# Target attention: queries spread into the padded operand by GpSimd copies, softmax normalised on VectorE before the probability transpose

A Trainium2 kernel in raw Bass, reviewed for correctness before it was run.

## The reference

~~~python
import numpy as np
import jax
import jax.numpy as jnp
def _softmax(x, axis=-1):
    return jax.nn.softmax(x, axis=axis)
def _gelu(x):
    return jax.nn.gelu(x, approximate=True)
def _silu(x):
    return jax.nn.silu(x)
def _sigmoid(x):
    return jax.nn.sigmoid(x)
def _layernorm(x, axis=-1, eps=1e-05):
    m = jnp.mean(x, axis=axis, keepdims=True)
    v = jnp.var(x, axis=axis, keepdims=True)
    return (x - m) / jnp.sqrt(v + eps)
def _scatter_add(tgt, idx, src, axis=0):
    return tgt.at[idx].add(src)
def _segment_sum(src, seg, n):
    return jax.ops.segment_sum(src, seg, n)
kernel_name = 'mk_rec_standalone_d1_rec_r8_dde62c'
def setup_inputs(seed: int=0):
    np.random.seed(seed)
    _w = jnp.asarray
    def _rec_inputs():
        import jax
        import jax.numpy as jnp
        _rk = jax.random.key(seed)
        r_target_item = -9.80646e-05 + 1.00041 * jax.random.normal(jax.random.fold_in(_rk, 1), (2048, 128), jnp.float32)
        r_history_sequence = -9.97791e-05 + 0.999858 * jax.random.normal(jax.random.fold_in(_rk, 2), (2048, 200, 128), jnp.float32)
        r_mask = jax.random.randint(jax.random.fold_in(_rk, 3), (2048, 200), 0, 2, jnp.int32)
        return (r_target_item, r_history_sequence, r_mask)
    r_target_item, r_history_sequence, r_mask = _rec_inputs()
    def _L0_rec_setup():
        import jax, jax.numpy as jnp
        import numpy as np
        B, S, D = (512, 200, 128)
        A, H = (128, 4)
        HD = A // H
        SCALE = HD ** 0.5
        NEG = -1000000000.0
        key = jax.random.key(seed)
        ks = jax.random.split(key, 7)
        return {'target_item': jax.random.normal(ks[0], (B, D), dtype=jnp.float32), 'history_sequence': jax.random.normal(ks[1], (B, S, D), dtype=jnp.float32), 'mask': jax.random.randint(ks[2], (B, S), 0, 2, dtype=jnp.int32), 'W_q': jax.random.normal(ks[3], (D, A), dtype=jnp.float32) / np.sqrt(D), 'W_k': jax.random.normal(ks[4], (D, A), dtype=jnp.float32) / np.sqrt(D), 'W_v': jax.random.normal(ks[5], (D, A), dtype=jnp.float32) / np.sqrt(D), 'W_o': jax.random.normal(ks[6], (A, D), dtype=jnp.float32) / np.sqrt(A)}
    _L0_rec_all = _L0_rec_setup()
    _L0_rec_in = {k: v for k, v in _L0_rec_all.items() if k in ('W_q', 'W_k', 'W_v', 'W_o')}
    del _L0_rec_all
    return {'r_target_item': r_target_item, 'r_history_sequence': r_history_sequence, 'r_mask': r_mask, 'L0_rec_W_q': _L0_rec_in['W_q'], 'L0_rec_W_k': _L0_rec_in['W_k'], 'L0_rec_W_v': _L0_rec_in['W_v'], 'L0_rec_W_o': _L0_rec_in['W_o']}
def reference(r_target_item, r_history_sequence, r_mask, L0_rec_W_q, L0_rec_W_k, L0_rec_W_v, L0_rec_W_o):
    import jax
    import jax.numpy as jnp
    def _L0_rec_ref(target_item, history_sequence, mask, W_q, W_k, W_v, W_o):
        import jax, jax.numpy as jnp
        import numpy as np
        B, S, D = (512, 200, 128)
        A, H = (128, 4)
        HD = A // H
        SCALE = HD ** 0.5
        NEG = -1000000000.0
        b = target_item.shape[0]
        q = (target_item @ W_q).reshape(b, H, HD)
        k = (history_sequence @ W_k).reshape(b, S, H, HD)
        v = (history_sequence @ W_v).reshape(b, S, H, HD)
        scores = jnp.einsum('bhd,bshd->bhs', q, k) / SCALE
        scores = jnp.where(mask[:, None, :] == 0, NEG, scores)
        attn = jax.nn.softmax(scores, axis=-1)
        out = jnp.einsum('bhs,bshd->bhd', attn, v).reshape(b, A)
        return out @ W_o
    y = _L0_rec_ref(r_target_item, r_history_sequence, r_mask, L0_rec_W_q, L0_rec_W_k, L0_rec_W_v, L0_rec_W_o)
    return y
_drawn_inputs = setup_inputs
def setup_inputs(seed=0):
    import zlib
    import numpy as np
    out = dict(_drawn_inputs(seed))
    spreads = {}
    factors = {}
    for name, (base, spread) in spreads.items():
        noise = np.random.default_rng([zlib.crc32(name.encode()), seed]).standard_normal(out[name].shape)
        drawn = base * np.exp(spread * noise) if base else spread * noise
        out[name] = jnp.asarray(drawn.astype(out[name].dtype))
    for name, factor in factors.items():
        out[name] = (out[name] * factor).astype(out[name].dtype)
    return out
~~~

## The kernel before

This version passed the check below.

~~~python
from contextlib import ExitStack
import concourse.bass as bass
from concourse import mybir
ALU = mybir.AluOpType
ACT = mybir.ActivationFunctionType
AX = mybir.AxisListType
F32 = mybir.dt.float32
I32 = mybir.dt.int32
def target_attention(nc, target, history, mask, w_q, w_k, w_v, w_o, out):
    B, S, D = history.shape
    P = 128
    H = 4
    HD = D // H
    Q = 32
    T = 25
    J = S // T
    A = 4
    B4 = 4
    GROUP = A * B4
    PAIR = 2 * GROUP
    NP = B // PAIR
    RING = 3
    SLOTS = 2 * RING
    ROUND = RING * PAIR
    NR = (NP + RING - 1) // RING
    BLOCKS = 3
    HALVES = ((0, 12), (12, T))
    TQ = 7
    NEG = 1e9
    INV_SCALE = float(HD) ** -0.5
    LOOPS = (NP - 1) // RING - 1
    assert D == P and GROUP * J == P and S == T * J and NP == RING * (LOOPS + 1) + 1
    history_v = history.rearrange("b (j t) d -> (b j) t d", t=T)
    with ExitStack() as ctx:
        def sb(name, shape, dt=F32):
            return ctx.enter_context(nc.sbuf_tensor(name, shape, dt))
        def ps(name, shape):
            return ctx.enter_context(nc.psum_tensor(name, shape, F32))
        def sem(name):
            return ctx.enter_context(nc.semaphore(name))
        hist = [sb(f"hist{n}", [P, T, D]) for n in range(SLOTS)]
        blocks = [sb(f"blocks{n}", [P, T, 4, Q]) for n in range(BLOCKS)]
        u_pad = [sb(f"u_pad{n}", [P, 2, B4, 4, Q]) for n in range(RING)]
        p_pad = [sb(f"p_pad{n}", [P, T, 2, Q]) for n in range(RING)]
        mask_sb = [sb(f"mask{n}", [P, S], I32) for n in range(RING)]
        neg_score = [sb(f"neg_score{n}", [P, S]) for n in range(2)]
        neg_max = sb("neg_max", [P, 1])
        probs = sb("probs", [P, TQ * Q])
        probs_t = sb("probs_t", [P, TQ, Q])
        row_sum = [sb(f"row_sum{n}", [P, 1]) for n in range(RING)]
        inv_sum = [sb(f"inv_sum{n}", [P, 1]) for n in range(RING)]
        inv_ctx = sb("inv_ctx", [P, 2])
        ctx_sb = sb("ctx_sb", [P, 2, D])
        ctx_t = sb("ctx_t", [P, H, ROUND])
        out_sb = sb("out_sb", [ROUND, D])
        x_sb = sb("x_sb", [ROUND, D])
        x_t = sb("x_t", [P, ROUND])
        u_sb = sb("u_sb", [P, H, ROUND])
        w_in = sb("w_in", [P, 4, P])
        w_t = sb("w_t", [P, 3, P])
        w_qk = sb("w_qk", [P, H, P])
        w_vo = sb("w_vo", [P, H, P])
        ident = sb("ident", [P, P])
        own = sb("own", [P, 8])
        place_sel = sb("place_sel", [P, 4, 2, B4, J])
        rep_sel = sb("rep_sel", [P, 4, A, Q])
        to_ctx = sb("to_ctx", [P, 2, 2, 2, 2, B4, H])
        par_sel = sb("par_sel", [P, 2, Q])
        ps_s = [ps(f"ps_s{n}", [P, 512]) for n in range(RING)]
        ps_c = [ps(f"ps_c{n}", [P, 512]) for n in range(2)]
        ps_p = ps("ps_p", [P, 512])
        ps_u = ps("ps_u", [P, 512])
        ps_y = ps("ps_y", [P, 512])
        qk_loaded = sem("qk_loaded")
        vo_loaded = sem("vo_loaded")
        x_loaded = sem("x_loaded")
        hist_loaded = [[sem(f"hist_loaded{n}_{h}") for h in range(2)] for n in range(SLOTS)]
        mask_loaded = [sem(f"mask_loaded{n}") for n in range(RING)]
        out_stored = sem("out_stored")
        ident_zero = sem("ident_zero")
        ident_ready = sem("ident_ready")
        u_pad_zero = sem("u_pad_zero")
        probs_zero = sem("probs_zero")
        own_ready = sem("own_ready")
        sel_ready = sem("sel_ready")
        w_t_done = sem("w_t_done")
        w_t_copied = sem("w_t_copied")
        w_v_t_done = sem("w_v_t_done")
        w_v_t_copied = sem("w_v_t_copied")
        w_qk_done = sem("w_qk_done")
        w_qk_copied = sem("w_qk_copied")
        w_vo_done = sem("w_vo_done")
        w_vo_copied = sem("w_vo_copied")
        x_t_done = sem("x_t_done")
        x_t_copied = sem("x_t_copied")
        u_done = sem("u_done")
        u_copied = sem("u_copied")
        u_rep_done = sem("u_rep_done")
        u_pad_ready = sem("u_pad_ready")
        turned = sem("turned")
        scores_done = sem("scores_done")
        filled = sem("filled")
        masked = sem("masked")
        max_ready = sem("max_ready")
        exp_done = sem("exp_done")
        probs_turned = sem("probs_turned")
        inv_ready = sem("inv_ready")
        placed = sem("placed")
        expanded = sem("expanded")
        ctx_done = sem("ctx_done")
        inv_placed = sem("inv_placed")
        inv_copied = sem("inv_copied")
        ctx_scaled = sem("ctx_scaled")
        ctx_t_done = sem("ctx_t_done")
        ctx_t_copied = sem("ctx_t_copied")
        y_done = sem("y_done")
        y_copied = sem("y_copied")
        block = ctx.enter_context(nc.Block())
        def wait(eng, semaphore, count):
            if not isinstance(count, int) or count > 0:
                eng.wait_ge(semaphore, count)
        def rows_of(rnd):
            return min(ROUND, B - rnd * ROUND)
        @block.sync
        def _(sp):
            for n, w in enumerate((w_q, w_k)):
                sp.dma_start(w_in[:, n, :], w).then_inc(qk_loaded, 16)
            sp.dma_start(x_sb[:, :], target[0:ROUND, :]).then_inc(x_loaded, 16)
            for p in range(NP):
                for i in range(2):
                    g = 2 * p + i
                    for h, (t0, t1) in enumerate(HALVES):
                        wait(sp, ctx_done, 2 * (p - RING) + h + 1)
                        sp.dma_start(
                            hist[g % SLOTS][:, t0:t1, :], history_v[g * P:(g + 1) * P, t0:t1, :],
                        ).then_inc(hist_loaded[g % SLOTS][h], 16)
                    if i == 0:
                        wait(sp, masked, p - RING + 1)
                        rows = mask[p * Q:(p + 1) * Q, :]
                        sp.dma_start(mask_sb[p % RING][:, :],
                                     rows.unsqueeze(1).broadcast_to([Q, H, S])).then_inc(mask_loaded[p % RING], 16)
                    if p == 0 and i == 0:
                        for n, w in ((2, w_v), (3, w_o)):
                            sp.dma_start(w_in[:, n, :], w).then_inc(vo_loaded, 16)
                if p % RING == 1 and p // RING + 1 < NR:
                    r = p // RING + 1
                    wait(sp, x_t_done, r)
                    sp.dma_start(x_sb[0:rows_of(r), :],
                                 target[r * ROUND:r * ROUND + rows_of(r), :]).then_inc(x_loaded, 16)
            sp.wait_ge(out_stored, 16 * NR)
        @block.gpsimd
        def _(pool):
            pool.memset(ident[:, :], 0.0).then_inc(ident_zero, 1)
            pool.wait_ge(ident_zero, 1)
            pool.affine_select(out=ident[:, :], in_=ident[:, :], compare_op=ALU.not_equal, fill=1.0,
                               base=0, pattern=[[-1, P]], channel_multiplier=1).then_inc(ident_ready, 1)
            for pad in u_pad:
                pool.memset(pad[:, :, :, :, :], 0.0).then_inc(u_pad_zero, 1)
            pool.memset(probs[:, :], 0.0).then_inc(probs_zero, 1)
            for n in range(2):
                pool.memset(neg_score[n][:, :], NEG).then_inc(filled, 1)
            pool.wait_ge(ident_ready, 1)
            for a in range(A):
                pool.tensor_copy(rep_sel[:, :, a, :],
                                 ident[:, :].rearrange("p (c d) -> p c d", c=4)).then_inc(sel_ready, 1)
            for l in range(2):
                pool.tensor_copy(place_sel[:, :, l], ident[:, :].rearrange("p (b x j) -> p x b j", b=B4, x=4),
                                 ).then_inc(sel_ready, 1)
            for alpha in range(2):
                for par in range(2):
                    pool.tensor_copy(
                        to_ctx[:, alpha, :, par],
                        ident[:, :].rearrange("p (b i l a h) -> p l i a b h", b=B4, i=2, l=2, a=2)[:, alpha],
                    ).then_inc(sel_ready, 1)
            shares = ident[:, :].rearrange("p (i e r) -> p e i r", i=2, e=2)
            pool.tensor_tensor(par_sel[:, :, :], shares[:, 0], shares[:, 1], ALU.add).then_inc(sel_ready, 1)
            for p in range(2, NP):
                pool.wait_ge(exp_done, p - 1)
                pool.memset(neg_score[p % 2][:, :], NEG).then_inc(filled, 1)
                if p % RING == 2 and p >= 2 * RING:
                    r = p // RING - 2
                    pool.wait_ge(y_copied, r + 1)
                    pool.dma_start(out[r * ROUND:(r + 1) * ROUND, :], out_sb[:, :]).then_inc(out_stored, 16)
            for r in range((NP - 3) // RING - 1, NR):
                pool.wait_ge(y_copied, r + 1)
                pool.dma_start(out[r * ROUND:r * ROUND + rows_of(r), :],
                               out_sb[0:rows_of(r), :]).then_inc(out_stored, 16)
        @block.tensor
        def _(pe):
            pe.wait_ge(ident_ready, 1)
            pe.wait_ge(qk_loaded, 32)
            for n in range(2):
                mm = pe.transpose(ps_p[:, n * P:(n + 1) * P], w_in[:, n, :], ident[:, :])
            mm.then_inc(w_t_done, 1)
            def transpose_target(r):
                pe.wait_ge(x_loaded, 16 * (r + 1))
                pe.transpose(ps_u[:, 0:ROUND], x_sb[:, :], ident[0:ROUND, 0:ROUND]).then_inc(x_t_done, 1)
            def combine(r):
                pe.wait_ge(x_t_copied, r + 1)
                for h in range(H):
                    mm = pe.matmul(ps_u[:, h * ROUND:(h + 1) * ROUND], w_qk[:, h, :], x_t[:, :],
                                   start=True, stop=True)
                mm.then_inc(u_done, 1)
            def replicate(p, ring, r):
                pe.wait_ge(u_copied, r + 1)
                wait(pe, u_pad_ready, p)
                for c in range(4):
                    mm = pe.matmul(
                        ps_u[:, :].rearrange("p (n c h) -> p c h n", c=4, h=H)[:, c],
                        rep_sel[:, c].rearrange("p a d -> p (a d)"),
                        u_sb[:, :, ring * PAIR:(ring + 1) * PAIR], start=True, stop=True)
                mm.then_inc(u_rep_done, 1)
            def scores(p, ring, i):
                pe.wait_ge(turned, 4 * p + 2 * i + 2)
                if i == 0:
                    pe.wait_ge(u_pad_ready, p + 1)
                slot = (2 * ring + i) % BLOCKS
                for c in range(4):
                    for b in range(B4):
                        mm = pe.matmul(
                            ps_s[ring][Q * b:Q * b + Q, 0:S].rearrange("p (t j) -> p t j", j=J),
                            u_pad[ring][:, i, b, c, :],
                            blocks[slot][:, :, c, J * b:J * b + J],
                            start=(i == 0 and c == 0), stop=(i == 1 and c == 3),
                        )
                mm.then_inc(scores_done, 1)
            def place(q):
                pe.wait_ge(probs_turned, q + 1)
                wait(pe, expanded, q)
                for x in range(4):
                    for alpha in range(2):
                        mm = pe.matmul(
                            ps_p[64 * alpha:64 * alpha + 64, 0:4 * TQ * 16].rearrange(
                                "p (q x i r) -> p x q i r", q=TQ, x=4, i=2)[:, x],
                            place_sel[:, x].rearrange("p l b j -> p (l b j)"),
                            probs_t[:, :, :].rearrange("p q (i l r) -> p l q i r", i=2, l=2)[:, alpha],
                            start=True, stop=True,
                        )
                mm.then_inc(placed, 1)
            def context(ring, half):
                t0, t1 = HALVES[half]
                for t in range(t0, t1, 2):
                    for alpha in range(2):
                        rows = slice(64 * alpha, 64 * alpha + 64)
                        for i in range(2):
                            for par in range(min(2, t1 - t)):
                                at = Q * (2 * i + par)
                                mm = pe.matmul(
                                    ps_c[alpha][at:at + Q, 0:D],
                                    p_pad[ring][rows, t + par, i, :],
                                    hist[2 * ring + i][rows, t + par, :],
                                    start=(t == 0), stop=(t + par + 2 >= T),
                                )
                mm.then_inc(ctx_done, 1)
            def place_inverse(q, ring, with_y=None):
                pe.wait_ge(inv_ready, q + 1)
                wait(pe, ctx_t_copied, q)
                if with_y is not None:
                    wait(pe, y_copied, with_y)
                for alpha in range(2):
                    mm = pe.matmul(
                        ps_y[:, 256 + alpha:257 + alpha],
                        to_ctx[:, alpha].rearrange("p i e a b h -> p (i e a b h)"),
                        inv_sum[ring][:, 0:1], start=True, stop=True)
                mm.then_inc(inv_placed, 1)
            def turn_context():
                for alpha in range(2):
                    mm = pe.matmul(ps_y[:, 64 * alpha:64 * alpha + 64], ctx_sb[:, alpha, :],
                                   par_sel[:, :, :].rearrange("p i r -> p (i r)"), start=True, stop=True)
                mm.then_inc(ctx_t_done, 1)
            def outputs(q):
                pe.wait_ge(ctx_t_copied, q)
                for h in range(H):
                    mm = pe.matmul(ps_y[0:ROUND, P:P + D], ctx_t[:, h, :], w_vo[:, h, :],
                                   start=(h == 0), stop=(h == H - 1))
                mm.then_inc(y_done, 1)
            def step(q, ring, r, first=False, ahead=True, replicates=True, combines=True):
                after = (ring + 1) % RING
                place(q)
                if replicates:
                    replicate(q + 2, (ring + 2) % RING, r + (1 if ring else 0))
                if ahead:
                    scores(q + 1, after, 0)
                pe.wait_ge(expanded, q + 1)
                if not first:
                    pe.wait_ge(ctx_scaled, 2 * q)
                    turn_context()
                context(ring, 0)
                whole = ring == 0 and not first
                if ring == 0 and combines:
                    pe.wait_ge(u_pad_ready, q + 3)
                    transpose_target(r + 1)
                if whole:
                    outputs(q)
                if ahead:
                    scores(q + 1, after, 1)
                if ring == 0 and combines:
                    combine(r + 1)
                context(ring, 1)
                place_inverse(q, ring, r if whole else None)
            transpose_target(0)
            pe.wait_ge(w_t_copied, 1)
            of_head = (ps_s[0], ps_s[1], ps_s[2], ps_c[0])
            for h in range(H):
                rows = slice(h * HD, (h + 1) * HD)
                pe.matmul(of_head[h][:, 0:P], w_t[rows, 0, :], w_t[rows, 1, :],
                          start=True, stop=True).then_inc(w_qk_done, 1)
            pe.wait_ge(w_qk_copied, 4)
            combine(0)
            pe.wait_ge(sel_ready, 11)
            replicate(0, 0, 0)
            replicate(1, 1, 0)
            pe.wait_ge(vo_loaded, 32)
            pe.transpose(ps_p[:, 2 * P:3 * P], w_in[:, 2, :], ident[:, :]).then_inc(w_v_t_done, 1)
            pe.wait_ge(w_v_t_copied, 1)
            for h in range(H):
                rows = slice(h * HD, (h + 1) * HD)
                pe.matmul(of_head[h][:, P:2 * P], w_t[rows, 2, :], w_in[rows, 3, :],
                          start=True, stop=True).then_inc(w_vo_done, 1)
            pe.wait_ge(w_vo_copied, 4)
            for i in range(2):
                scores(0, 0, i)
            step(0, 0, 0, first=True)
            with pe.Fori(0, LOOPS) as r:
                step(3 * r + 1, 1, r)
                step(3 * r + 2, 2, r)
                step(3 * r + 3, 0, r + 1)
            step(NP - 3, 1, NR - 2)
            step(NP - 2, 2, NR - 2, replicates=False)
            step(NP - 1, 0, NR - 1, ahead=False, replicates=False, combines=False)
            pe.wait_ge(ctx_scaled, 2 * NP)
            turn_context()
            outputs(NP)
        @block.scalar
        def _(act):
            act.wait_ge(w_t_done, 1)
            act.copy(w_t[:, 0:2, :], ps_p[:, 0:2 * P].rearrange("p (n c) -> p n c", n=2)).then_inc(w_t_copied, 1)
            def copy_target(r):
                act.wait_ge(x_t_done, r + 1)
                wait(act, u_done, r)
                act.copy(x_t[:, :], ps_u[:, 0:ROUND]).then_inc(x_t_copied, 1)
            def copy_combined(r):
                act.wait_ge(u_done, r + 1)
                wait(act, u_rep_done, min(RING * r, NP))
                act.copy(u_sb[:, :, :], ps_u[:, 0:H * ROUND].rearrange("p (h n) -> p h n", h=H)).then_inc(u_copied, 1)
            def spread(p):
                act.wait_ge(u_rep_done, p + 1)
                act.wait_ge(u_pad_zero, min(p + 1, RING))
                wait(act, scores_done, 2 * (p - RING) + 2)
                source = ps_u[:, :].rearrange("p (i a m h) -> p a i m h", i=2, a=A, h=H)
                for a in range(A):
                    pad = u_pad[p % RING][Q * a:Q * a + Q, 0, 0, 0, H * a:H * a + H]
                    to = bass.AP(pad.tensor, pad.offset, [list(pad.ap[0]), [16 * Q + 16, 2], [Q, 16], [1, H]])
                    op = act.copy(to, source[Q * a:Q * a + Q, a])
                op.then_inc(u_pad_ready, 1)
            def exponent(p):
                act.wait_ge(max_ready, p + 1)
                wait(act, probs_turned, p)
                wait(act, inv_ready, p - RING + 1)
                if p == 0:
                    act.wait_ge(probs_zero, 1)
                act.activation(probs[:, 0:S], neg_score[p % 2][:, :], ACT.Exp, bias=neg_max[:, 0:1],
                               scale=-1.0, accum_out=row_sum[p % RING][:, 0:1]).then_inc(exp_done, 1)
            def expand(p):
                act.wait_ge(placed, p + 1)
                act.wait_ge(own_ready, 1)
                wait(act, ctx_done, 2 * (p - RING) + 2)
                source = ps_p[:, 0:T * 16].rearrange("p (n l h) -> p l n h", l=2, h=H)
                for k in range(8):
                    op = act.activation(
                        p_pad[p % RING][:, :, :, H * k:H * k + H].rearrange("p t i h -> p (t i) h"),
                        source[:, k // 4], ACT.Copy, scale=own[:, k:k + 1])
                op.then_inc(expanded, 1)
            def finish(p):
                act.wait_ge(inv_placed, p + 1)
                act.copy(inv_ctx[:, :], ps_y[:, 256:258]).then_inc(inv_copied, 1)
                act.wait_ge(ctx_done, 2 * p + 2)
                act.wait_ge(inv_copied, p + 1)
                wait(act, ctx_t_done, p)
                for alpha in range(2):
                    act.activation(ctx_sb[:, alpha, :], ps_c[alpha][:, 0:D], ACT.Copy,
                                   scale=inv_ctx[:, alpha:alpha + 1]).then_inc(ctx_scaled, 1)
            def copy_context(p):
                act.wait_ge(ctx_t_done, p + 1)
                wait(act, y_done, p // RING)
                at = (p % RING) * PAIR
                act.copy(
                    ctx_t[:, :, at:at + PAIR].rearrange("p h (i l n) -> p i l n h", i=2, l=2),
                    ps_y[:, 0:P].rearrange("p (l i n h) -> p i l n h", l=2, i=2, h=H),
                ).then_inc(ctx_t_copied, 1)
            def store(r):
                act.wait_ge(y_done, r + 1)
                wait(act, out_stored, 16 * r)
                act.copy(out_sb[:, :], ps_y[0:ROUND, P:P + D]).then_inc(y_copied, 1)
            copy_target(0)
            of_head = (ps_s[0], ps_s[1], ps_s[2], ps_c[0])
            for h in range(H):
                act.wait_ge(w_qk_done, h + 1)
                act.mul(w_qk[:, h, :], of_head[h][:, 0:P], -INV_SCALE).then_inc(w_qk_copied, 1)
            copy_combined(0)
            spread(0)
            spread(1)
            act.wait_ge(w_v_t_done, 1)
            act.copy(w_t[:, 2, :], ps_p[:, 2 * P:3 * P]).then_inc(w_v_t_copied, 1)
            for h in range(H):
                act.wait_ge(w_vo_done, h + 1)
                act.copy(w_vo[:, h, :], of_head[h][:, P:2 * P]).then_inc(w_vo_copied, 1)
            for q in range(NP):
                exponent(q)
                if q >= 1:
                    finish(q - 1)
                expand(q)
                if q + 2 < NP:
                    spread(q + 2)
                if q >= 1:
                    copy_context(q - 1)
                if q % RING == 0 and q // RING + 1 < NR:
                    copy_target(q // RING + 1)
                if q % RING == 0 and q >= RING:
                    store(q // RING - 1)
                if q % RING == 0 and q // RING + 1 < NR:
                    copy_combined(q // RING + 1)
            finish(NP - 1)
            copy_context(NP - 1)
            store(NR - 1)
        @block.vector
        def _(dve):
            dve.wait_ge(ident_ready, 1)
            dve.tensor_reduce(own[:, :], ident[:, :].rearrange("p (l k j) -> p k l j", l=2, k=8),
                              AX.XY, ALU.add).then_inc(own_ready, 1)
            def turn(p, i, half):
                g = 2 * p + i
                t0, t1 = HALVES[half]
                dve.wait_ge(hist_loaded[g % SLOTS][half], 16 * (g // SLOTS + 1))
                wait(dve, scores_done, g - BLOCKS + 1)
                dve.transpose(
                    blocks[g % BLOCKS][:, t0:t1].rearrange("p t c k -> p (t c k)"),
                    hist[g % SLOTS][:, t0:t1, :].rearrange("p t d -> p (t d)"),
                ).then_inc(turned, 1)
            def maximum(p):
                dve.wait_ge(scores_done, 2 * p + 2)
                dve.wait_ge(filled, p + 1)
                dve.wait_ge(mask_loaded[p % RING], 16 * (p // RING + 1))
                dve.copy_predicated(neg_score[p % 2][:, :], mask_sb[p % RING][:, :],
                                    ps_s[p % RING][:, 0:S]).then_inc(masked, 1)
                dve.wait_ge(masked, p + 1)
                wait(dve, exp_done, p)
                dve.tensor_reduce(neg_max[:, 0:1], neg_score[p % 2][:, :], AX.X, ALU.min).then_inc(max_ready, 1)
            def turn_probs(p):
                dve.wait_ge(exp_done, p + 1)
                wait(dve, placed, p)
                dve.transpose(probs_t[:, :, :].rearrange("p q r -> p (q r)"), probs[:, :]).then_inc(probs_turned, 1)
            def inverse(p):
                wait(dve, inv_placed, p - RING + 1)
                dve.reciprocal(inv_sum[p % RING][:, :], row_sum[p % RING][:, :]).then_inc(inv_ready, 1)
            for p in range(NP + 1):
                if p < NP:
                    turn(p, 0, 0)
                if p >= 1:
                    maximum(p - 1)
                if p < NP:
                    turn(p, 0, 1)
                if p >= 1:
                    turn_probs(p - 1)
                    inverse(p - 1)
                if p < NP:
                    turn(p, 1, 0)
                    turn(p, 1, 1)
_INS = ["r_target_item", "r_history_sequence", "r_mask",
        "L0_rec_W_q", "L0_rec_W_k", "L0_rec_W_v", "L0_rec_W_o"]
def kernel(**inputs):
    import numpy as np
    import concourse.bacc as bacc
    from concourse.bass_utils import run_bass_kernel_spmd
    nc = bacc.Bacc("TRN2", target_bir_lowering=False, num_devices=1)
    arrays, args = {}, []
    for name in _INS:
        a = np.asarray(inputs[name])
        if name == "r_mask":
            a = a.reshape(-1, 2, 4, 4, 8, 25).transpose(0, 3, 1, 2, 5, 4).reshape(-1, 200)
        a = np.ascontiguousarray(a)
        arrays[name] = a
        args.append(nc.dram_tensor(name, a.shape, mybir.dt.from_np(a.dtype), kind="ExternalInput").ap())
    out = nc.dram_tensor("out", arrays["r_target_item"].shape, F32, kind="ExternalOutput").ap()
    target_attention(nc, *args, out)
    return run_bass_kernel_spmd(nc, [arrays], core_ids=[0]).results[0]["out"]
~~~

## The change

The change removes two pieces of TensorE work. The combined query vectors are no longer replicated by selector matmuls through `ps_u`; GpSimd copies them straight from `u_sb` into the block-diagonal `u_pad`, crossing 32-partition quadrants. The softmax reciprocal is applied on VectorE, which writes normalised `weights` before the 32x32 transpose, so the matmuls and copies that carried `inv_sum` to the context rows go away. `probs` and `row_sum` become two deep, and the output stores move to new places in the GpSimd queue.

~~~diff
--- before.py
+++ after.py
@@ -28,8 +28,9 @@
     TQ = 7
     NEG = 1e9
     INV_SCALE = float(HD) ** -0.5
     LOOPS = (NP - 1) // RING - 1
+    PAD = 0
     assert D == P and GROUP * J == P and S == T * J and NP == RING * (LOOPS + 1) + 1
     history_v = history.rearrange("b (j t) d -> (b j) t d", t=T)
     with ExitStack() as ctx:
         def sb(name, shape, dt=F32):
@@ -44,13 +45,13 @@
         p_pad = [sb(f"p_pad{n}", [P, T, 2, Q]) for n in range(RING)]
         mask_sb = [sb(f"mask{n}", [P, S], I32) for n in range(RING)]
         neg_score = [sb(f"neg_score{n}", [P, S]) for n in range(2)]
         neg_max = sb("neg_max", [P, 1])
-        probs = sb("probs", [P, TQ * Q])
+        probs = [sb(f"probs{n}", [P, S]) for n in range(2)]
         probs_t = sb("probs_t", [P, TQ, Q])
-        row_sum = [sb(f"row_sum{n}", [P, 1]) for n in range(RING)]
-        inv_sum = [sb(f"inv_sum{n}", [P, 1]) for n in range(RING)]
-        inv_ctx = sb("inv_ctx", [P, 2])
+        row_sum = [sb(f"row_sum{n}", [P, 1]) for n in range(2)]
+        inv_sum = sb("inv_sum", [P, 1])
+        weights = sb("weights", [P, TQ * Q])
         ctx_sb = sb("ctx_sb", [P, 2, D])
         ctx_t = sb("ctx_t", [P, H, ROUND])
         out_sb = sb("out_sb", [ROUND, D])
         x_sb = sb("x_sb", [ROUND, D])
@@ -62,10 +63,8 @@
         w_vo = sb("w_vo", [P, H, P])
         ident = sb("ident", [P, P])
         own = sb("own", [P, 8])
         place_sel = sb("place_sel", [P, 4, 2, B4, J])
-        rep_sel = sb("rep_sel", [P, 4, A, Q])
-        to_ctx = sb("to_ctx", [P, 2, 2, 2, 2, B4, H])
         par_sel = sb("par_sel", [P, 2, Q])
         ps_s = [ps(f"ps_s{n}", [P, 512]) for n in range(RING)]
         ps_c = [ps(f"ps_c{n}", [P, 512]) for n in range(2)]
         ps_p = ps("ps_p", [P, 512])
@@ -79,9 +78,11 @@
         out_stored = sem("out_stored")
         ident_zero = sem("ident_zero")
         ident_ready = sem("ident_ready")
         u_pad_zero = sem("u_pad_zero")
-        probs_zero = sem("probs_zero")
+        weights_zero = sem("weights_zero")
+        inv_ready = sem("inv_ready")
+        weighted = sem("weighted")
         own_ready = sem("own_ready")
         sel_ready = sem("sel_ready")
         w_t_done = sem("w_t_done")
         w_t_copied = sem("w_t_copied")
@@ -94,24 +95,20 @@
         x_t_done = sem("x_t_done")
         x_t_copied = sem("x_t_copied")
         u_done = sem("u_done")
         u_copied = sem("u_copied")
-        u_rep_done = sem("u_rep_done")
         u_pad_ready = sem("u_pad_ready")
         turned = sem("turned")
         scores_done = sem("scores_done")
         filled = sem("filled")
         masked = sem("masked")
         max_ready = sem("max_ready")
         exp_done = sem("exp_done")
         probs_turned = sem("probs_turned")
-        inv_ready = sem("inv_ready")
         placed = sem("placed")
         expanded = sem("expanded")
         ctx_done = sem("ctx_done")
-        inv_placed = sem("inv_placed")
-        inv_copied = sem("inv_copied")
-        ctx_scaled = sem("ctx_scaled")
+        ctx_copied = sem("ctx_copied")
         ctx_t_done = sem("ctx_t_done")
         ctx_t_copied = sem("ctx_t_copied")
         y_done = sem("y_done")
         y_copied = sem("y_copied")
@@ -155,34 +152,46 @@
             pool.affine_select(out=ident[:, :], in_=ident[:, :], compare_op=ALU.not_equal, fill=1.0,
                                base=0, pattern=[[-1, P]], channel_multiplier=1).then_inc(ident_ready, 1)
             for pad in u_pad:
                 pool.memset(pad[:, :, :, :, :], 0.0).then_inc(u_pad_zero, 1)
-            pool.memset(probs[:, :], 0.0).then_inc(probs_zero, 1)
+            pool.memset(weights[:, :], 0.0).then_inc(weights_zero, 1)
             for n in range(2):
                 pool.memset(neg_score[n][:, :], NEG).then_inc(filled, 1)
             pool.wait_ge(ident_ready, 1)
-            for a in range(A):
-                pool.tensor_copy(rep_sel[:, :, a, :],
-                                 ident[:, :].rearrange("p (c d) -> p c d", c=4)).then_inc(sel_ready, 1)
             for l in range(2):
                 pool.tensor_copy(place_sel[:, :, l], ident[:, :].rearrange("p (b x j) -> p x b j", b=B4, x=4),
                                  ).then_inc(sel_ready, 1)
-            for alpha in range(2):
-                for par in range(2):
-                    pool.tensor_copy(
-                        to_ctx[:, alpha, :, par],
-                        ident[:, :].rearrange("p (b i l a h) -> p l i a b h", b=B4, i=2, l=2, a=2)[:, alpha],
-                    ).then_inc(sel_ready, 1)
             shares = ident[:, :].rearrange("p (i e r) -> p e i r", i=2, e=2)
             pool.tensor_tensor(par_sel[:, :, :], shares[:, 0], shares[:, 1], ALU.add).then_inc(sel_ready, 1)
-            for p in range(2, NP):
-                pool.wait_ge(exp_done, p - 1)
-                pool.memset(neg_score[p % 2][:, :], NEG).then_inc(filled, 1)
-                if p % RING == 2 and p >= 2 * RING:
-                    r = p // RING - 2
+            pool.wait_ge(u_pad_zero, RING)
+            def spread(p):
+                pool.wait_ge(u_copied, p // RING + 1)
+                wait(pool, scores_done, 2 * (p - RING) + 2)
+                at = (p % RING) * PAIR
+                source = u_sb[:, :, at:at + PAIR].rearrange("p h (i a b) -> p a i b h", i=2, a=A)
+                for k in range(4):
+                    wait(pool, u_pad_ready, 16 * p + 4 * k)
+                    for a in range(A):
+                        c = (a + k) % 4
+                        pad = u_pad[p % RING][Q * a:Q * a + Q, 0, 0, c, H * a:H * a + H]
+                        to = bass.AP(pad.tensor, pad.offset,
+                                     [list(pad.ap[0]), [16 * Q + 16, 2], [4 * Q, B4], [1, H]])
+                        pool.tensor_copy(to, source[Q * c:Q * c + Q, a]).then_inc(u_pad_ready, 1)
+            pool.wait_ge(sel_ready, 3)
+            spread(0)
+            spread(1)
+            for p in range(NP):
+                if p + 2 < NP:
+                    pool.wait_ge(exp_done, p + 1)
+                    pool.wait_ge(u_pad_ready, 16 * p + 32)
+                    pool.memset(neg_score[p % 2][:, :], NEG).then_inc(filled, 1)
+                    pool.wait_ge(filled, p + 3)
+                    spread(p + 2)
+                if p % RING == 1 and p > RING:
+                    r = p // RING - 1
                     pool.wait_ge(y_copied, r + 1)
                     pool.dma_start(out[r * ROUND:(r + 1) * ROUND, :], out_sb[:, :]).then_inc(out_stored, 16)
-            for r in range((NP - 3) // RING - 1, NR):
+            for r in range((NP - 1) // RING - 1, NR):
                 pool.wait_ge(y_copied, r + 1)
                 pool.dma_start(out[r * ROUND:r * ROUND + rows_of(r), :],
                                out_sb[0:rows_of(r), :]).then_inc(out_stored, 16)
         @block.tensor
@@ -192,29 +201,21 @@
             for n in range(2):
                 mm = pe.transpose(ps_p[:, n * P:(n + 1) * P], w_in[:, n, :], ident[:, :])
             mm.then_inc(w_t_done, 1)
             def transpose_target(r):
+                wait(pe, u_copied, r)
                 pe.wait_ge(x_loaded, 16 * (r + 1))
                 pe.transpose(ps_u[:, 0:ROUND], x_sb[:, :], ident[0:ROUND, 0:ROUND]).then_inc(x_t_done, 1)
             def combine(r):
                 pe.wait_ge(x_t_copied, r + 1)
                 for h in range(H):
                     mm = pe.matmul(ps_u[:, h * ROUND:(h + 1) * ROUND], w_qk[:, h, :], x_t[:, :],
                                    start=True, stop=True)
                 mm.then_inc(u_done, 1)
-            def replicate(p, ring, r):
-                pe.wait_ge(u_copied, r + 1)
-                wait(pe, u_pad_ready, p)
-                for c in range(4):
-                    mm = pe.matmul(
-                        ps_u[:, :].rearrange("p (n c h) -> p c h n", c=4, h=H)[:, c],
-                        rep_sel[:, c].rearrange("p a d -> p (a d)"),
-                        u_sb[:, :, ring * PAIR:(ring + 1) * PAIR], start=True, stop=True)
-                mm.then_inc(u_rep_done, 1)
             def scores(p, ring, i):
                 pe.wait_ge(turned, 4 * p + 2 * i + 2)
                 if i == 0:
-                    pe.wait_ge(u_pad_ready, p + 1)
+                    pe.wait_ge(u_pad_ready, 16 * p + 16)
                 slot = (2 * ring + i) % BLOCKS
                 for c in range(4):
                     for b in range(B4):
                         mm = pe.matmul(
@@ -251,19 +252,8 @@
                                     hist[2 * ring + i][rows, t + par, :],
                                     start=(t == 0), stop=(t + par + 2 >= T),
                                 )
                 mm.then_inc(ctx_done, 1)
-            def place_inverse(q, ring, with_y=None):
-                pe.wait_ge(inv_ready, q + 1)
-                wait(pe, ctx_t_copied, q)
-                if with_y is not None:
-                    wait(pe, y_copied, with_y)
-                for alpha in range(2):
-                    mm = pe.matmul(
-                        ps_y[:, 256 + alpha:257 + alpha],
-                        to_ctx[:, alpha].rearrange("p i e a b h -> p (i e a b h)"),
-                        inv_sum[ring][:, 0:1], start=True, stop=True)
-                mm.then_inc(inv_placed, 1)
             def turn_context():
                 for alpha in range(2):
                     mm = pe.matmul(ps_y[:, 64 * alpha:64 * alpha + 64], ctx_sb[:, alpha, :],
                                    par_sel[:, :, :].rearrange("p i r -> p (i r)"), start=True, stop=True)
@@ -273,32 +263,27 @@
                 for h in range(H):
                     mm = pe.matmul(ps_y[0:ROUND, P:P + D], ctx_t[:, h, :], w_vo[:, h, :],
                                    start=(h == 0), stop=(h == H - 1))
                 mm.then_inc(y_done, 1)
-            def step(q, ring, r, first=False, ahead=True, replicates=True, combines=True):
+            def step(q, ring, r, first=False, ahead=True, combines=True):
                 after = (ring + 1) % RING
                 place(q)
-                if replicates:
-                    replicate(q + 2, (ring + 2) % RING, r + (1 if ring else 0))
                 if ahead:
                     scores(q + 1, after, 0)
                 pe.wait_ge(expanded, q + 1)
                 if not first:
-                    pe.wait_ge(ctx_scaled, 2 * q)
+                    pe.wait_ge(ctx_copied, 2 * q)
                     turn_context()
                 context(ring, 0)
-                whole = ring == 0 and not first
                 if ring == 0 and combines:
-                    pe.wait_ge(u_pad_ready, q + 3)
                     transpose_target(r + 1)
-                if whole:
+                if ring == 0 and not first:
                     outputs(q)
                 if ahead:
                     scores(q + 1, after, 1)
                 if ring == 0 and combines:
                     combine(r + 1)
                 context(ring, 1)
-                place_inverse(q, ring, r if whole else None)
             transpose_target(0)
             pe.wait_ge(w_t_copied, 1)
             of_head = (ps_s[0], ps_s[1], ps_s[2], ps_c[0])
             for h in range(H):
@@ -306,11 +291,9 @@
                 pe.matmul(of_head[h][:, 0:P], w_t[rows, 0, :], w_t[rows, 1, :],
                           start=True, stop=True).then_inc(w_qk_done, 1)
             pe.wait_ge(w_qk_copied, 4)
             combine(0)
-            pe.wait_ge(sel_ready, 11)
-            replicate(0, 0, 0)
-            replicate(1, 1, 0)
+            pe.wait_ge(sel_ready, 3)
             pe.wait_ge(vo_loaded, 32)
             pe.transpose(ps_p[:, 2 * P:3 * P], w_in[:, 2, :], ident[:, :]).then_inc(w_v_t_done, 1)
             pe.wait_ge(w_v_t_copied, 1)
             for h in range(H):
@@ -320,16 +303,18 @@
             pe.wait_ge(w_vo_copied, 4)
             for i in range(2):
                 scores(0, 0, i)
             step(0, 0, 0, first=True)
+            for _ in range(PAD):
+                pe.nop()
             with pe.Fori(0, LOOPS) as r:
                 step(3 * r + 1, 1, r)
                 step(3 * r + 2, 2, r)
                 step(3 * r + 3, 0, r + 1)
             step(NP - 3, 1, NR - 2)
-            step(NP - 2, 2, NR - 2, replicates=False)
-            step(NP - 1, 0, NR - 1, ahead=False, replicates=False, combines=False)
-            pe.wait_ge(ctx_scaled, 2 * NP)
+            step(NP - 2, 2, NR - 2)
+            step(NP - 1, 0, NR - 1, ahead=False, combines=False)
+            pe.wait_ge(ctx_copied, 2 * NP)
             turn_context()
             outputs(NP)
         @block.scalar
         def _(act):
@@ -340,28 +325,15 @@
                 wait(act, u_done, r)
                 act.copy(x_t[:, :], ps_u[:, 0:ROUND]).then_inc(x_t_copied, 1)
             def copy_combined(r):
                 act.wait_ge(u_done, r + 1)
-                wait(act, u_rep_done, min(RING * r, NP))
+                wait(act, u_pad_ready, 16 * RING * r)
                 act.copy(u_sb[:, :, :], ps_u[:, 0:H * ROUND].rearrange("p (h n) -> p h n", h=H)).then_inc(u_copied, 1)
-            def spread(p):
-                act.wait_ge(u_rep_done, p + 1)
-                act.wait_ge(u_pad_zero, min(p + 1, RING))
-                wait(act, scores_done, 2 * (p - RING) + 2)
-                source = ps_u[:, :].rearrange("p (i a m h) -> p a i m h", i=2, a=A, h=H)
-                for a in range(A):
-                    pad = u_pad[p % RING][Q * a:Q * a + Q, 0, 0, 0, H * a:H * a + H]
-                    to = bass.AP(pad.tensor, pad.offset, [list(pad.ap[0]), [16 * Q + 16, 2], [Q, 16], [1, H]])
-                    op = act.copy(to, source[Q * a:Q * a + Q, a])
-                op.then_inc(u_pad_ready, 1)
             def exponent(p):
                 act.wait_ge(max_ready, p + 1)
-                wait(act, probs_turned, p)
-                wait(act, inv_ready, p - RING + 1)
-                if p == 0:
-                    act.wait_ge(probs_zero, 1)
-                act.activation(probs[:, 0:S], neg_score[p % 2][:, :], ACT.Exp, bias=neg_max[:, 0:1],
-                               scale=-1.0, accum_out=row_sum[p % RING][:, 0:1]).then_inc(exp_done, 1)
+                wait(act, weighted, p - 1)
+                act.activation(probs[p % 2][:, :], neg_score[p % 2][:, :], ACT.Exp, bias=neg_max[:, 0:1],
+                               scale=-1.0, accum_out=row_sum[p % 2][:, 0:1]).then_inc(exp_done, 1)
             def expand(p):
                 act.wait_ge(placed, p + 1)
                 act.wait_ge(own_ready, 1)
                 wait(act, ctx_done, 2 * (p - RING) + 2)
@@ -371,16 +343,12 @@
                         p_pad[p % RING][:, :, :, H * k:H * k + H].rearrange("p t i h -> p (t i) h"),
                         source[:, k // 4], ACT.Copy, scale=own[:, k:k + 1])
                 op.then_inc(expanded, 1)
             def finish(p):
-                act.wait_ge(inv_placed, p + 1)
-                act.copy(inv_ctx[:, :], ps_y[:, 256:258]).then_inc(inv_copied, 1)
                 act.wait_ge(ctx_done, 2 * p + 2)
-                act.wait_ge(inv_copied, p + 1)
                 wait(act, ctx_t_done, p)
                 for alpha in range(2):
-                    act.activation(ctx_sb[:, alpha, :], ps_c[alpha][:, 0:D], ACT.Copy,
-                                   scale=inv_ctx[:, alpha:alpha + 1]).then_inc(ctx_scaled, 1)
+                    act.copy(ctx_sb[:, alpha, :], ps_c[alpha][:, 0:D]).then_inc(ctx_copied, 1)
             def copy_context(p):
                 act.wait_ge(ctx_t_done, p + 1)
                 wait(act, y_done, p // RING)
                 at = (p % RING) * PAIR
@@ -397,10 +365,8 @@
             for h in range(H):
                 act.wait_ge(w_qk_done, h + 1)
                 act.mul(w_qk[:, h, :], of_head[h][:, 0:P], -INV_SCALE).then_inc(w_qk_copied, 1)
             copy_combined(0)
-            spread(0)
-            spread(1)
             act.wait_ge(w_v_t_done, 1)
             act.copy(w_t[:, 2, :], ps_p[:, 2 * P:3 * P]).then_inc(w_v_t_copied, 1)
             for h in range(H):
                 act.wait_ge(w_vo_done, h + 1)
@@ -409,10 +375,8 @@
                 exponent(q)
                 if q >= 1:
                     finish(q - 1)
                 expand(q)
-                if q + 2 < NP:
-                    spread(q + 2)
                 if q >= 1:
                     copy_context(q - 1)
                 if q % RING == 0 and q // RING + 1 < NR:
                     copy_target(q // RING + 1)
@@ -447,13 +411,18 @@
                 wait(dve, exp_done, p)
                 dve.tensor_reduce(neg_max[:, 0:1], neg_score[p % 2][:, :], AX.X, ALU.min).then_inc(max_ready, 1)
             def turn_probs(p):
                 dve.wait_ge(exp_done, p + 1)
+                if p == 0:
+                    dve.wait_ge(weights_zero, 1)
+                wait(dve, probs_turned, p)
+                dve.reciprocal(inv_sum[:, :], row_sum[p % 2][:, :]).then_inc(inv_ready, 1)
+                dve.wait_ge(inv_ready, p + 1)
+                dve.tensor_scalar(weights[:, 0:S], probs[p % 2][:, :], inv_sum[:, 0:1], None,
+                                  ALU.mult).then_inc(weighted, 1)
+                dve.wait_ge(weighted, p + 1)
                 wait(dve, placed, p)
-                dve.transpose(probs_t[:, :, :].rearrange("p q r -> p (q r)"), probs[:, :]).then_inc(probs_turned, 1)
-            def inverse(p):
-                wait(dve, inv_placed, p - RING + 1)
-                dve.reciprocal(inv_sum[p % RING][:, :], row_sum[p % RING][:, :]).then_inc(inv_ready, 1)
+                dve.transpose(probs_t[:, :, :].rearrange("p q r -> p (q r)"), weights[:, :]).then_inc(probs_turned, 1)
             for p in range(NP + 1):
                 if p < NP:
                     turn(p, 0, 0)
                 if p >= 1:
@@ -461,9 +430,8 @@
                 if p < NP:
                     turn(p, 0, 1)
                 if p >= 1:
                     turn_probs(p - 1)
-                    inverse(p - 1)
                 if p < NP:
                     turn(p, 1, 0)
                     turn(p, 1, 1)
 _INS = ["r_target_item", "r_history_sequence", "r_mask",
~~~

## The check

The check is the build for the chip, then a run in the instruction-level simulator with its race detector on. The run must end, and the outputs must be finite and agree with the reference within bounds. The ways it can end:

A. it passes
B. a data race: two accesses to the same memory (SBUF, PSUM or DRAM) that nothing orders, a PSUM bank conflict among them
C. a semaphore race: a wait that different increments can meet, or an increment or clear that is not ordered with a wait and can change what the wait sees
D. deadlock or hang: instructions wait on each other for ever, whether the build finds the cycle, the simulator stops, or the run times out
E. NaN or inf turns up in an output or on the way
F. wrong values: finite, but they differ from the reference by more than the check allows
G. a read of memory that was never written or still holds another tile's data, or an access out of bounds
H. the build refuses the kernel: no space, an operand or instruction that the hardware rules do not allow, or a check of the builder such as low-precision accumulation
I. the chip stops the program with an error

## The review, before the run

**Spread layout.** The removed path gave `u_pad[32a+d, i, b, c, 16i+4a+h] = u_sb[32c+d, h, (i a b)]`.
- The new source `"p h (i a b) -> p a i b h"`, taken at `[Q*c:Q*c+Q, a]`, and the target steps `[16*Q+16, 2], [4*Q, B4], [1, H]` give the same map.
- The largest free offset is 96+12+528+384+3 = 1023 of 1024, so it stays in bounds.
- Both sides are [32, 2, 4, 4]. Start partitions are multiples of 32, and input and output quadrants differ when k > 0.

**Order inside GpSimd.** The Trainium skill's "GPSIMD Engine Reference" says consecutive Pool instructions are no barrier between cores.
- The zeroing is closed by `pool.wait_ge(u_pad_zero, RING)`.
- Each group of four copies has distinct source and target quadrants.
- `wait(pool, u_pad_ready, 16 * p + 4 * k)` closes each group before the next, so the count is exact even if copies within a group finish in any order.
- The `neg_score` refill is fenced by `16 * p + 32` before it and `filled, p + 3` after it.

**u_pad and u_sb against other engines.**
- PE waits `16 * p + 16`, which is all the copies of pair p.
- Overwriting `u_pad` waits `scores_done` 2(p-3)+2, the last reader of that slot.
- `copy_combined(r)` waits 48r, so all pairs of earlier rounds have been read out of `u_sb`.
- `spread(p)` waits `u_copied` p//3+1.

**ps_u.** `transpose_target(r)` now waits `u_copied` r, so ACT has finished the last read. `combine` waits `x_t_copied`. Only columns 0 to 383 are read, and all are written.

**Softmax buffers.**
- `exponent(q)` waits `weighted` q-1, so `probs[q%2]` and `row_sum[q%2]` of pair q-2 have been consumed.
- On DVE, `inv_ready` and `weighted` close the two read-after-write steps.
- `probs_turned` p guards rewriting `inv_sum` and `weights`; `placed` p guards `probs_t`.
- Columns 200 to 223 of `weights` are zeroed once, awaited through `weights_zero`, and never rewritten.
- Each row holds one sample and head over all 200 keys, so scaling before the transpose equals the old scaling of the context. fp32 throughout.

**ps_y and ps_c without `place_inverse`.** This place lost explicit waits on `ctx_t_copied` and `y_copied`.
- `turn_context` in step q waits `ctx_copied` 2q. That increment comes from `finish(q-1)`, which ACT issues after `copy_context(q-2)` and any earlier `store`.
- ACT in-order completion was already relied on: `expand` increments only after its eighth write.
- `outputs(q)` still waits `ctx_t_copied` q.
- `ps_c` is rewritten only after both alpha copies; `ctx_sb` only after `ctx_t_done`.

**Deadlock.** The tight spot is ACT at q=3r, where `copy_combined(r+1)` waits 48(r+1).
- That needs `spread(3r+2)` at Pool trip 3r, which needs `exp_done` 3r+1 (just issued), `u_copied` r+1 and `scores_done` 6r. All are already due.
- Before that, Pool stores round r-2 at trip 3r-2. It needs `y_copied` r-1, given by ACT at q=3(r-1).
- `store(r-1)` at q=3r needs `out_stored` 16(r-1), which is that same DMA.
- At the start, `copy_combined(1)` needs 48, and `spread(2)` needs only `exp_done` 1 and `u_copied` 1.

**Totals.**
- Stores at trips 4, 7, …, 61 cover rounds 0 to 19, and the tail covers 20 and 21, so `out_stored` reaches 352 as SP expects.
- `outputs` runs 21+1 = 22 times.
- `ctx_copied` ends at 128 and `u_pad_ready` at 1024.
- `sel_ready` is now 3, with exactly three increments.

**Space and build.** Removing `rep_sel` and `to_ctx` outweighs the added buffers. `PAD = 0` emits no nop.

**Least trust.** The cross-quadrant `pool.tensor_copy(to, source[Q * c:Q * c + Q, a])`, for operand rules and for how the detector treats Pool ordering. Next is `ps_y`, now ordered only through ACT program order. No counterexample was found in either.

Chances: A 84, B 5, C 3, D 2, E 1, F 2, G 1, H 2, I 0.

Forecast: A

## The result

The version passed the check.

## An earlier try

An earlier version of this change deadlocked:

~~~text
DeadlockException: Deadlock detected!
simulate(): machine quiescent with 6 timeline(s) still parked — deadlock:
  core 0 I-149: parked on SemWait { wait: SyncWait { sync_type: semaphore, id: 149, ant_name: Some("ctx_done"), wait_mode: sem_ge_imm, wait_value: Some(15), wait_reg: None }, receive_overhead_ns: 0 }
  core 0 I-2667: parked on SemWait { wait: SyncWait { sync_type: semaphore, id: 146, ant_name: Some("probs_turned"), wait_mode: sem_ge_reg, wait_value: None, wait_reg: Some("PE_tmp_2663") }, receive_overhead_ns: 12 }
  core 0 I-3776: parked on SemWait { wait: SyncWait { sync_type: semaphore, id: 118, ant_name: Some("out_stored"), wait_mode: sem_ge_imm, wait_value: Some(16), wait_reg: None }, receive_overhead_ns: 8 }
  core 0 I-3778: parked on DeviceAcquire { device: Engine { engine: Activation, component: WAIT_STAGE }, role: OTHER, parts: DeviceParts { mask: 65535, mode: 0 } }
  core 0 I-5363: parked on SemWait { wait: SyncWait { sync_type: semaphore, id: 145, ant_name: Some("exp_done"), wait_mode: sem_ge_imm, wait_value: Some(8), wait_reg: None }, receive_overhead_ns: 11 }
[cut]
~~~

From that version to this one:

~~~diff
--- before.py
+++ after.py
@@ -186,11 +186,11 @@
                     pool.memset(neg_score[p % 2][:, :], NEG).then_inc(filled, 1)
                     pool.wait_ge(filled, p + 3)
                     spread(p + 2)
-                if p % RING == 2 and p >= 2 * RING:
-                    r = p // RING - 2
+                if p % RING == 1 and p > RING:
+                    r = p // RING - 1
                     pool.wait_ge(y_copied, r + 1)
                     pool.dma_start(out[r * ROUND:(r + 1) * ROUND, :], out_sb[:, :]).then_inc(out_stored, 16)
-            for r in range((NP - 3) // RING - 1, NR):
+            for r in range((NP - 1) // RING - 1, NR):
                 pool.wait_ge(y_copied, r + 1)
                 pool.dma_start(out[r * ROUND:r * ROUND + rows_of(r), :],
                                out_sb[0:rows_of(r), :]).then_inc(out_stored, 16)
~~~

## Why

The riskiest place is the store loop in the GpSimd queue, and the earlier try decides it.

**The earlier deadlock.** On ScalarE, round q=6 runs `exponent(6)`, `finish(5)`, `expand(6)`, `copy_context(5)`, `copy_target(3)` and then `store(1)`. That store waits `out_stored` 16, the store of round 0. `exponent(7)` and `exponent(8)` come after it in ScalarE's code.

On GpSimd, the old rule `if p % RING == 2 and p >= 2 * RING:` put round 0's DMA at trip 8. It came after trip 7's wait for `exp_done` 8 and trip 8's wait for 9. At that point ScalarE had made `exp_done` 7.

So ScalarE waited for a DMA behind GpSimd's waits, and GpSimd waited for exponents behind ScalarE's wait. The message agrees:
- `out_stored` is parked at 16.
- `exp_done` is parked at 8, the value both GpSimd trip 7 and VectorE's `turn_probs(7)` need.
- `ctx_done` at 15 is SP's load for pair 10.

The list is cut, so which of those two engines owns the printed `exp_done` entry is not settled.

The kernel before the change had the same store condition and passed. Its trip p waited `exp_done` p-1, so trip 8 needed 7. The new loop handles pair p+2 in trip p and waits p+1. The old condition therefore became two trips too late.

**The fix.** Round s is now stored at trip 3s+4, after `exp_done` 3s+5 from `exponent(3s+4)`. The waiter, `store(s+1)`, sits at q=3s+6, after that exponent. By the same count trip 3s+6 would still work and trip 3s+7 would not (neither was run). Trips 4 to 61 store rounds 0 to 19, and `range((NP - 1) // RING - 1, NR)` stores 20 and 21, so every round is stored once.

**GpSimd spread.** `wait(pool, u_pad_ready, 16 * p + 4 * k)` at k=0 stops pair p until pair p-1 has given all its increments. TensorE's `pe.wait_ge(u_pad_ready, 16 * p + 16)` therefore cannot be met by a later pair's copies. Whether the fences at k=1 to 3, or the ones around the `neg_score` memset, are needed for the pass was not run.

**u_sb reuse.** `wait(act, u_pad_ready, 16 * RING * r)` holds the overwrite until the three pairs of each earlier round are copied. A count left in the old unit, one per pair, would release it too early (not run).

**ps_u.** The new `wait(pe, u_copied, r)` replaces the ordering that the replicate chain gave, so the transpose does not overwrite columns still being read.

**ps_y.** `turn_context` in step q waits `ctx_copied` 2q. `finish(q-1)` gives it, after `copy_context(q-2)` and any earlier `store` in ScalarE's order. Inside a step, `pe.wait_ge(expanded, q + 1)` just before it gives the same order, since `expand(q)` also comes after them on ScalarE.

**Softmax.** `inv_ready` and `weighted` separate the reciprocal, the multiply and the transpose. `wait(act, weighted, p - 1)` protects the two-deep `probs` and `row_sum`. Columns 200 to 223 of `weights` are zeroed once and never rewritten. Dividing each row by its own sum before the transpose is the same mathematics as scaling the context afterwards, and the comparison passed.

## On a chip

The "GPSIMD Engine Reference" page says that each core serves its own 16 partitions in ordinary compute, and nothing shown runs a GpSimd copy from one 32-partition quadrant to another on a chip. The simulator accepted `pool.tensor_copy(to, source[Q * c:Q * c + Q, a])`; its result on silicon is open.

## The review in hindsight

The forecast of a pass was right. The deciding step was tracing ScalarE at q=3r against the GpSimd trips, including "`store(r-1)` at q=3r needs `out_stored` 16(r-1), which is that same DMA". That is the loop on which the earlier try stopped.

One link was left implicit, though the review's larger `exp_done` 3r+1 (just issued) covers it. The review says of the DMA at trip 3r-2 that "It needs `y_copied` r-1", but GpSimd reaches that DMA only past `pool.wait_ge(exp_done, p + 1)`, here 3r-1. `exponent(3r-2)` gives it before `store(r-1)`, so the conclusion holds. It is nevertheless the wait that closed the cycle in the earlier version.

The places it trusted least, the cross-quadrant copy and `ps_y`, raised no complaint in the run.

## What to carry to other kernels

When a loop's trips are renumbered so that each trip handles later work, recompute every side job placed by trip number. A store condition that passed at the old numbering deadlocked at the new one because the waits ahead of it in the queue had moved by two. For such a job, list all the waits its engine passes first, and check that each is satisfied by code that comes before the point where the other engine waits for the job.
